# A change to a kernel

A Trainium2 kernel in raw Bass. Each change is traced through the code before it is run; then its result is given, and at the end why.

## The inputs

From the reference program:

~~~python
kernel_name = 'mk_macaron_d1_jaxref_r8_a09fb3'
_drawn_inputs = setup_inputs
def setup_inputs(seed: int=0):
    np.random.seed(seed)
    _w = jnp.asarray
    def _L0_attn_setup():
        import jax, jax.numpy as jnp
        import numpy as np
        HIDDEN = 256
        HEADS = 16
        HEAD_DIM = HIDDEN // HEADS
        NEG = -10000000000.0
        key = jax.random.key(seed)
        k1, k2, k3 = jax.random.split(key, 3)
        x = jax.random.normal(k1, (2, 256, HIDDEN), dtype=jnp.float32)
        w_qkv = jax.random.normal(k2, (HIDDEN, 3 * HIDDEN), dtype=jnp.float32) / np.sqrt(HIDDEN)
        w_out = jax.random.normal(k3, (HIDDEN, HIDDEN), dtype=jnp.float32) / np.sqrt(HIDDEN)
        return {'x': x, 'w_qkv': w_qkv, 'w_out': w_out}
    _L0_attn_in = _L0_attn_setup()
    def _L0_ffn_setup():
        import jax, jax.numpy as jnp
        import numpy as np
        B, S, H, E, I, TOPK = (1, 128, 256, 16, 128, 2)
        SCALE = 1.0
        key = jax.random.key(seed)
        k0, k1, k2, k3 = jax.random.split(key, 4)
        hidden_states = jax.random.normal(k0, (B, S, H), dtype=jnp.float32)
        gate_w = jax.random.normal(k1, (E, H), dtype=jnp.float32) * 0.02
        gate_up_proj = jax.random.normal(k2, (E, H, 2 * I), dtype=jnp.float32) / np.sqrt(H)
        down_proj = jax.random.normal(k3, (E, I, H), dtype=jnp.float32) / np.sqrt(I)
        return {'hidden_states': hidden_states, 'gate_w': gate_w, 'gate_up_proj': gate_up_proj, 'down_proj': down_proj}
    _L0_ffn_in = _L0_ffn_setup()
    _d = {'L0_attn_x': _L0_attn_in['x'], 'L0_attn_w_qkv': _L0_attn_in['w_qkv'], 'L0_attn_w_out': _L0_attn_in['w_out'], 'L0_ffn_gate_w': _L0_ffn_in['gate_w'], 'L0_ffn_gate_up_proj': _L0_ffn_in['gate_up_proj'], 'L0_ffn_down_proj': _L0_ffn_in['down_proj']}
    _x0 = _d['L0_attn_x']
    _d['L0_attn_x'] = jax.random.normal(jax.random.fold_in(jax.random.key(seed), 1), (16, 256, 256), dtype=_x0.dtype)
    del _x0
    return _d
def setup_inputs(seed=0):
    import zlib
    import numpy as np
    out = dict(_drawn_inputs(seed))
    spreads = {}
    factors = {}
    for name, (base, spread) in spreads.items():
        noise = np.random.default_rng([zlib.crc32(name.encode()), seed]).standard_normal(out[name].shape)
        drawn = base * np.exp(spread * noise) if base else spread * noise
        out[name] = jnp.asarray(drawn.astype(out[name].dtype))
    for name, factor in factors.items():
        out[name] = (out[name] * factor).astype(out[name].dtype)
    return out
~~~

## The kernel

This version passes the check below. Parts that the changes do not touch are left out, as marked.

~~~python
import concourse.bass as bass
from concourse import mybir
from contextlib import ExitStack
F32 = mybir.dt.float32
BF16 = mybir.dt.bfloat16
U32 = mybir.dt.uint32
I32 = mybir.dt.int32
ALU = mybir.AluOpType
ACT = mybir.ActivationFunctionType
AX = mybir.AxisListType
P = 128
def macaron_block(nc, x_in, w_qkv, w_out, gate_w, gate_up, down, out, stages=("ffn", "attn", "ffn")):
    B, S, H = x_in.shape
    NT = B * S // P
    HC = H // P
    E = gate_w.shape[0]
    I = down.shape[1]
    TOPK = 2
    NE_T = B * S * TOPK // P + E
    RING = 4
    NK = NE_T // RING
    LOADS = 4
    EPS = 1e-5
    HEADS, D = 16, H // 16
    NEG = -1e30
    SLOTS = 7
    VW = 32
    G = HEADS // 4
    NF = stages.count("ffn")
    x_tiles = x_in.rearrange("b (n p) h -> p (b n) h", p=P)
    out_tiles = out.rearrange("b (n p) h -> p (b n) h", p=P)
    grouped_in = nc.dram_tensor("grouped_in", [NE_T * P, H], F32).ap()
    grouped_out = nc.dram_tensor("grouped_out", [NE_T * P, H], F32).ap()
    ctx = ExitStack()
    with ctx:
        def sb(name, shape, dt=F32):
            return ctx.enter_context(nc.sbuf_tensor(name, shape, dt))
        def sem(name):
            return ctx.enter_context(nc.semaphore(name))
        bank = [ctx.enter_context(nc.psum_tensor(f"bank{i}", [P, 512], F32)) for i in range(8)]
        shared = sb("shared", [P, 4 * HEADS * S // 2])
        taken = [0]
        def lay(n, dims, **sizes):
            taken[0] += n
            assert taken[0] <= 4 * HEADS * S // 2
            return shared[:, taken[0] - n:taken[0]].rearrange(dims, **sizes)
# ... lines 47 to 68 left out
        xnT = sb("xnT", [P, 2, HC, P])
# ... lines 70 to 92 left out
        eid = sb("eid", [1, NE_T], I32)
        wqkv_sb = sb("wqkv_sb", [P, HC, 3 * H])
        wout_sb = sb("wout_sb", [P, HC, H])
        ident_b = sb("ident_b", [P, P], BF16)
# ... lines 97 to 99 left out
        anT = sb("anT", [P, HC, S])
        stack = [sb(f"stack{u}", [P, 2, HEADS, SLOTS, D], BF16) for u in range(2)]
        left = [sb(f"left{u}", [P, 2, HEADS, D]) for u in range(2)]
# ... lines 103 to 108 left out
        nmax = sb("nmax", [P, 2, P], BF16)
        nmaxT = [sb(f"nmaxT{i}", [P, S], BF16) for i in range(2)]
# ... lines 111 to 115 left out
        attT = sb("attT", [P, HC, P])
# ... lines 117 to 122 left out
        xeT = sb("xeT", [P, 2, HC, P])
# ... lines 124 to 141 left out
        pool_turn = sem("pool_turn")
# ... lines 143 to 151 left out
        at = {n: sem(f"{n}_at") for n in (
            "var_ready", "std_ready", "rstd_ready", "an_ready", "an_transposed", "anT_ready", "qk_done", "hi_ready",
            "left_ready", "mid_ready", "low_ready", "parts_copied", "highs_copied", "v_done", "v_ready",
            "fill_done", "fill_act", "fill_dve", "score_done", "max_ready", "nmax_step", "nmax_ready", "nmax_transposed",
            "nmaxT_ready", "scoreT_done", "exp_ready", "masked", "pv_done", "oT_ready", "o_transposed",
            "rsum_ready", "att_ready", "att_transposed", "attT_ready", "proj_done", "x_done")}
# ... lines 158 to 163 left out
        def link(dve, ins):
            count[0] += 1
            ins.then_inc(step, 1)
            dve.wait_ge(step, count[0])
        block = ctx.enter_context(nc.Block())
        FRONT = [("f", n) for n in ("norm", "qk0", "qk1", "v")] + [("fill", i) for i in range(8)] \
            + [("score", i) for i in range(3 * G)] + [("f", "max")]
        BACK = []
        for g in range(G):
            BACK += [("scoreT", 3 * g + i) for i in range(3)]
            if g:
                BACK += [("pv", g - 1)]
        BACK += [("pv", G - 1)] + [(n, u) for u in range(2) for n in ("untranspose", "transpose", "project")]
        def both():
            order, n = [], max(len(FRONT), len(BACK))
            for i in range(n):
                order += [(0, st) for st in FRONT[i * len(FRONT) // n:(i + 1) * len(FRONT) // n]]
                order += [(1, st) for st in BACK[i * len(BACK) // n:(i + 1) * len(BACK) // n]]
            return order
        BOTH = both()
        def batches(eng, part):
            for st in FRONT:
                part(st, 0, 0)
            for back, st in BOTH:
                part(st, 1 - back, 1 - back)
            with eng.Fori(1, B // 2) as m:
                for i in range(2):
                    for back, st in BOTH:
                        part(st, m * 2 + (i - back), (i - back) % 2)
            for st in BACK:
                part(st, B - 1, (B - 1) % 2)
        def later(eng, s, b, per, n):
            if isinstance(b, int) and per * b + n <= 0:
                return
            eng.wait_ge(s, b * per + n)
        bankA, bankB, bankC = bank[5], bank[6], bank[7]
        def fill_of(i):
            return i // 4, i // 2 % 2, i % 2 * 8, (bankA, bankB)[i % 2]
        def score_of(n):
            return (0, 4 * n, 4) if n < G else (1, 2 * (n - G), 2)
        def scoreT_of(n):
            g, i = n // 3, n % 3
            return (0, 4 * g + 2 * i, 2) if i < 2 else (1, 4 * g, 4)
        def attn_pool(pool):
            def part(st, b, p):
                kind, n = st
                if kind in ("f",) and n in ("qk0", "qk1"):
                    u = int(n[2])
                    later(pool, at["hi_ready"], b, 2, u + 1)
                    pool.sem_inc(pool_turn, 1)
                    for qk, to in ((0, 3), (1, 5)):
                        last = nc.gpsimd.tensor_copy(stack[u][:, qk, :, to:to + 2, :],
                                                     stack[u][:, qk, :, 0:1, :].broadcast_to([P, HEADS, 2, D]))
                    last.then_inc(at["highs_copied"], 1)
                if kind == "scoreT" and n % 3:
                    g, second = n // 3, n % 3 == 2
                    later(pool, at["exp_ready"], b, 3 * G, n + 1)
                    pool.sem_inc(pool_turn, 1)
                    m = (pr1 if second else pr0)[g % 2][:, :, 0:P]
                    nc.gpsimd.affine_select(out=m, in_=m, compare_op=ALU.is_ge, fill=0.0, base=0,
                                            pattern=[[0, 4], [1, P]], channel_multiplier=-1).then_inc(at["masked"], 1)
            batches(pool, part)
        def attn_tensor(pe):
            pe.wait_ge(wqkv_scaled, 1)
            pe.wait_ge(wout_loaded, 16)
            pe.wait_ge(att_consts, 5)
            def qk_product(u, b, dst):
                for c in range(HC):
                    last = nc.tensor.matmul(dst[:, :], anT[:, c, u * P:(u + 1) * P], wqkv_sb[:, c, 0:2 * H],
                                            start=(c == 0), stop=(c == HC - 1))
                last.then_inc(at["qk_done"], 1)
            def part(st, b, p):
                kind, n = st
                if st == ("f", "norm"):
                    later(pe, at["an_ready"], b, 2, 2)
                    later(pe, at["nmaxT_ready"], b, 1, 0)
                    for u in range(2):
                        for c in range(HC):
                            last = nc.tensor.transpose(bankA[:, c * S + u * P:c * S + (u + 1) * P],
                                                       an[:, u, c * P:(c + 1) * P], ident[:, :])
                    last.then_inc(at["an_transposed"], 1)
                elif st == ("f", "qk0"):
                    later(pe, at["anT_ready"], b, 1, 1)
                    later(pe, at["fill_dve"], b, 4, 0)
                    qk_product(0, b, bankB)
                elif st == ("f", "qk1"):
                    qk_product(1, b, bankA)
                elif st == ("f", "v"):
                    later(pe, at["left_ready"], b, 2, 1)
                    for u in range(2):
                        for c in range(HC):
# ... lines 255 to 271 left out
                elif kind == "score":
# ... lines 273 to 280 left out
                    diag = dst[:, :].rearrange("p (h k) -> p h k", k=w)[:, :, u * P:(u + 1) * P]
                    nc.tensor.matmul(diag, ident_b[:, :], future[:, 0:nh, :], start=False, stop=True,
                                     skip_group_check=True).then_inc(at["score_done"], 1)
                elif st == ("f", "max"):
                    later(pe, at["nmax_ready"], b, 1, 1)
                    later(pe, at["fill_act"], b, 4, 4)
                    for u in range(2):
                        last = nc.tensor.transpose(bankA[:, :].bitcast(BF16)[:, u * P:(u + 1) * P], nmax[:, u, :], ident_b[:, :])
                    last.then_inc(at["nmax_transposed"], 1)
                elif kind == "scoreT":
                    kt, h0, nh = scoreT_of(n)
# ... lines 292 to 301 left out
                elif kind == "pv":
                    later(pe, at["masked"], b, 2 * G, 2 * n + 2)
                    later(pe, at["oT_ready"], b, G, n)
                    if n == 0:
                        later(pe, at["x_done"], b, 2, 0)
                    cols = n % 2 * S
                    for kt in range(2):
                        for j in range(4):
# ... lines 310 to 332 left out
        def attn_scalar(act):
            act.wait_ge(at["var_ready"], 1)
            nc.scalar.activation(std[:, :], var[:, :], ACT.Sqrt).then_inc(at["std_ready"], 1)
            def part(st, b, p):
                kind, n = st
                if st == ("f", "norm"):
                    later(act, at["an_transposed"], b, 1, 1)
                    nc.scalar.activation(anT[:, :, :].rearrange("p c n -> p (c n)"), bankA[:, :], ACT.Copy).then_inc(at["anT_ready"], 1)
                elif kind == "f" and n in ("qk0", "qk1"):
                    u = int(n[2])
                    src = (bankB, bankA)[u]
                    later(act, at["qk_done"], b, 2, u + 1)
                    nc.scalar.activation(stack[u][:, :, :, 0, :].rearrange("p a h d -> p (a h) d"),
                                         src[:, :].rearrange("p (h d) -> p h d", d=D), ACT.Copy).then_inc(at["hi_ready"], 1)
                    later(act, at["left_ready"], b, 2, u + 1)
                    nc.scalar.activation(stack[u][:, :, :, 1, :].rearrange("p a h d -> p (a h) d"),
                                         left[u][:, :, :, :].rearrange("p a h d -> p (a h) d"), ACT.Copy).then_inc(at["mid_ready"], 1)
                elif kind == "fill" and n % 2 == 0:
                    u, qk, h0, src = fill_of(n)
                    later(act, at["fill_done"], b, 8, n + 1)
                    dst = (qT, kT)[qk][p]
                    nc.scalar.activation(dst[:, h0:h0 + 8, u * P:(u + 1) * P],
                                         src[:, :].bitcast(BF16)[0:SLOTS * D, :].rearrange("p (h n) -> p h n", n=P),
                                         ACT.Copy).then_inc(at["fill_act"], 1)
                elif st == ("f", "max"):
                    later(act, at["nmax_transposed"], b, 1, 1)
                    nc.scalar.activation(nmaxT[p][:, :], bankA[:, :].bitcast(BF16)[:, 0:S], ACT.Copy).then_inc(at["nmaxT_ready"], 1)
                elif kind == "scoreT":
                    kt, h0, nh = scoreT_of(n)
                    g = n // 3
                    later(act, at["scoreT_done"], b, 3 * G, n + 1)
                    if n % 3 == 0:
                        later(act, at["pv_done"], b, G, g - 1)
                    dst = pr1[g % 2][:, :, :] if kt else pr0[g % 2][:, h0 % 4:h0 % 4 + 2, :]
                    nc.scalar.activation(dst.rearrange("p h n -> p (h n)"), bank[n % 3][:, :], ACT.Exp).then_inc(at["exp_ready"], 1)
                elif kind == "transpose":
                    later(act, at["att_transposed"], b, 2, n + 1)
                    nc.scalar.activation(attT[:, :, :].rearrange("p c n -> p (c n)"), bankC[:, 0:H], ACT.Copy).then_inc(at["attT_ready"], 1)
            batches(act, part)
        def attn_vector(dve):
            layernorm_scale(dve, at)
            def split(u, b):
                src = (bankB, bankA)[u]
                later(dve, at["hi_ready"], b, 2, u + 1)
                nc.vector.tensor_tensor(left[u][:, :, :, :].rearrange("p a h d -> p (a h) d"),
                                        src[:, :].rearrange("p (h d) -> p h d", d=D),
                                        stack[u][:, :, :, 0, :].rearrange("p a h d -> p (a h) d"), ALU.subtract)\
                    .then_inc(at["left_ready"], 1)
            def split_low(u, b):
                later(dve, at["mid_ready"], b, 2, u + 1)
                nc.vector.tensor_tensor(stack[u][:, :, :, 2, :].rearrange("p a h d -> p (a h) d"),
                                        left[u][:, :, :, :].rearrange("p a h d -> p (a h) d"),
                                        stack[u][:, :, :, 1, :].rearrange("p a h d -> p (a h) d"), ALU.subtract)\
                    .then_inc(at["low_ready"], 1)
                later(dve, at["low_ready"], b, 2, u + 1)
                for qk, to in ((0, 5), (1, 3)):
                    last = nc.vector.tensor_copy(stack[u][:, qk, :, to:to + 2, :], stack[u][:, qk, :, 1:3, :])
                last.then_inc(at["parts_copied"], 1)
            def part(st, b, p):
                kind, n = st
                if st == ("f", "norm"):
                    later(dve, at["an_transposed"], b, 1, 0)
                    for u in range(2):
                        normalise(an[:, u, :], b * 2 + u).then_inc(at["an_ready"], 1)
                elif st == ("f", "qk0"):
                    split(0, b)
                elif st == ("f", "qk1"):
                    split(1, b)
                    split_low(0, b)
                elif st == ("f", "v"):
                    later(dve, at["v_done"], b, 1, 1)
                    nc.vector.tensor_copy(v_sb[p][:, :, :, 0:D], bankB[:, :].rearrange("p (u h d) -> p u h d", u=2, d=D))\
                        .then_inc(at["v_ready"], 1)
                    split_low(1, b)
                elif kind == "fill" and n % 2 == 1:
                    u, qk, h0, src = fill_of(n)
                    later(dve, at["fill_done"], b, 8, n + 1)
                    dst = (qT, kT)[qk][p]
                    nc.vector.tensor_copy(dst[:, h0:h0 + 8, u * P:(u + 1) * P],
                                          src[:, :].bitcast(BF16)[0:SLOTS * D, :].rearrange("p (h n) -> p h n", n=P))\
                        .then_inc(at["fill_dve"], 1)
                elif kind == "score":
                    u, h0, nh = score_of(n)
                    later(dve, at["score_done"], b, 3 * G, n + 1)
                    nc.vector.tensor_reduce(mx[:, u, h0:h0 + nh], bank[3 + n % 2][:, :].rearrange("p (h k) -> p h k", h=nh),
                                            AX.X, ALU.max).then_inc(at["max_ready"], 1)
                elif st == ("f", "max"):
                    later(dve, at["max_ready"], b, 3 * G, 3 * G)
                    nc.vector.tensor_scalar(nmax[:, :, 0:HEADS], mx[:, :, :], -1.0, None, ALU.mult).then_inc(at["nmax_step"], 1)
                    later(dve, at["nmax_step"], b, 3, 1)
                    nc.vector.scalar_tensor_tensor(out=nleft[:, :, :], in0=mx[:, :, :], scalar=-1.0, in1=nmax[:, :, 0:HEADS],
                                                   op0=ALU.mult, op1=ALU.subtract).then_inc(at["nmax_step"], 1)
                    later(dve, at["nmax_step"], b, 3, 2)
                    nc.vector.tensor_copy(nmax[:, :, HEADS:2 * HEADS], nleft[:, :, :]).then_inc(at["nmax_step"], 1)
                    later(dve, at["nmax_step"], b, 3, 3)
                    nc.vector.tensor_tensor(nmax[:, :, 2 * HEADS:3 * HEADS], nleft[:, :, :], nmax[:, :, HEADS:2 * HEADS],
                                            ALU.subtract).then_inc(at["nmax_ready"], 1)
                elif kind == "pv":
                    later(dve, at["pv_done"], b, G, n + 1)
                    nc.vector.tensor_copy(oT[:, n, :], bankC[:, n % 2 * S:(n % 2 + 1) * S]).then_inc(at["oT_ready"], 1)
                elif kind == "untranspose":
                    later(dve, at["o_transposed"], b, 2, n + 1)
                    o = bankC[:, :].rearrange("p (h d) -> p h d", d=VW)
                    nc.vector.reciprocal(rsum[:, :], o[:, :, D]).then_inc(at["rsum_ready"], 1)
                    later(dve, at["rsum_ready"], b, 2, n + 1)
                    nc.vector.tensor_tensor(att[:, :].rearrange("p (h d) -> p h d", d=D), o[:, :, 0:D],
                                            rsum[:, :].unsqueeze(2).broadcast_to([P, HEADS, D]), ALU.mult).then_inc(at["att_ready"], 1)
                elif kind == "project":
                    later(dve, at["proj_done"], b, 2, n + 1)
                    t = b * 2 + n
                    nc.vector.tensor_tensor(x_sb[:, t, :], bankC[:, 0:H], x_sb[:, t, :], ALU.add).then_inc(at["x_done"], 1)
                    later(dve, at["x_done"], b, 2, n + 1)
                    row_stats(t)
            batches(dve, part)
        def ffn_sync(sp, f):
            s = ffn[f]
            def load(r, k):
                sp.dma_start(xe[:, r, :], grouped_in[bass.ds((k * RING + r) * P, P), :]).then_inc(s["xe_loaded"][r], 16)
            def store(r, k):
                sp.wait_ge(s["ye_ready"], k * RING + r + 1)
                sp.dma_start(grouped_out[bass.ds((k * RING + r) * P, P), :], ye[:, r, :]).then_inc(s["ye_stored"][r], 16)
            for r in range(RING):
                sp.wait_ge(s["scattered"][r], 16 * TOPK * NT // RING)
            for r in range(RING):
                load(r, 0)
            with sp.Fori(0, NK - 1) as k:
                for r in range(RING):
                    store(r, k)
                    sp.wait_ge(s["xe_transposed"], k * RING + r + 1)
                    load(r, k + 1)
            for r in range(RING):
                store(r, NK - 1)
        @block.sync
        def _(sp):
            step_ = NT // LOADS
            for c in range(LOADS):
                sp.dma_start(x_sb[:, c * step_:(c + 1) * step_, :], x_tiles[:, c * step_:(c + 1) * step_, :]).then_inc(x_loaded[c], 16)
            for g in range(0, E, 4):
                if g == 4:
                    sp.dma_start(wqkv_sb[:, :, :], w_qkv.rearrange("(c p) f -> p c f", p=P)).then_inc(wqkv_loaded, 16)
                    sp.dma_start(wout_sb[:, :, :], w_out.rearrange("(c p) f -> p c f", p=P)).then_inc(wout_loaded, 16)
                for c in range(HC):
                    sp.dma_start(wgu_sb[:, g:g + 4, c, :],
                                 gate_up[g:g + 4, c * P:(c + 1) * P, :].rearrange("e p f -> p e f")).then_inc(wgu_loaded, 16)
                sp.dma_start(wd_sb[:, g:g + 4, :], down[g:g + 4].rearrange("e i h -> i e h")).then_inc(wd_loaded, 16)
            for n, st in enumerate(stages):
                if st == "ffn":
                    ffn_sync(sp, stages[:n].count("ffn"))
            s = ffn[NF - 1]
            with sp.Fori(0, NT // 2) as k:
                sp.wait_ge(s["x_done"], k * 2 + 2)
                sp.dma_start(out_tiles[:, bass.ds(k * 2, 2), :], x_sb[:, bass.ds(k * 2, 2), :]).then_inc(stored, 16)
            sp.wait_ge(stored, 16 * (NT // 2))
        def ffn_pool(pool, f):
            s = ffn[f]
# ... lines 488 to 548 left out
        def ffn_tensor(pe, f):
# ... lines 550 to 568 left out
            nc.tensor.matmul(bank[3][:, :], tri[:, :], picks_v, start=True, stop=True)
            nc.tensor.matmul(bank[4][:, :], ones[:, :], picks_v, start=True, stop=True).then_inc(s["counts_done"], 1)
            def transpose_in(r, k, loaded):
                u = r % 2
                j = k * RING + r
                pe.wait_ge(s["xe_loaded"][r], 16 * loaded)
                for c in range(HC):
                    last = nc.tensor.transpose(bank[u][:, c * P:(c + 1) * P], xe[:, r, c * P:(c + 1) * P], ident[:, :])
                last.then_inc(s["xe_transposed"], 1)
            def gate_up_mm(r, j, e):
                u = r % 2
                pe.wait_ge(s["xeT_ready"], j + 1)
                for c in range(HC):
                    last = nc.tensor.matmul(bank[2 + u][:, 0:2 * I], xeT[:, u, c, :], wgu_sb[:, e, c, :],
                                            start=(c == 0), stop=(c == HC - 1))
                last.then_inc(s["gu_done"], 1)
            def transpose_hid(r, j):
                u = r % 2
                pe.wait_ge(s["hid_ready"], j + 1)
                nc.tensor.transpose(bank[4 + u][:, 0:P], hid[:, u, :], ident[:, :]).then_inc(s["hid_transposed"], 1)
            def down_mm(u, j, e):
                pe.wait_ge(s["hidT_ready"], j + 1)
                nc.tensor.matmul(bank[6 + u][:, 0:H], hidT[:, u, :], wd_sb[:, e, :], start=True, stop=True).then_inc(s["down_done"], 1)
            pe.wait_ge(s["eid_ready"], 1)
            if f == 0:
                pe.wait_ge(wgu_loaded, 16 * HC * (E // 4))
                pe.wait_ge(wd_loaded, 16 * (E // 4))
            def rounds(k, before, after):
                e = [pe.value_load(eid[0:1, bass.ds(k * RING + r, 1)], min_val=0, max_val=E - 1) for r in range(RING)]
                for r in range(RING):
                    j = k * RING + r
                    gate_up_mm(r, j, e[r])
                    if after or r < RING - 1:
                        n = (r + 1) % RING
                        transpose_in(n, k + (r + 1) // RING, k + (r + 1) // RING + 1)
                    if before or r > 0:
                        down_mm((r + 1) % 2, j - 1, e_prev[0] if r == 0 else e[r - 1])
                    transpose_hid(r, j)
                return e[RING - 1]
            transpose_in(0, 0, 1)
            e_prev = [None]
            rounds_first = rounds(0, False, True)
            with pe.Fori(1, NK - 1) as k:
                e_prev[0] = pe.value_load(eid[0:1, bass.ds(k * RING - 1, 1)], min_val=0, max_val=E - 1)
                rounds(k, True, True)
            e_prev[0] = pe.value_load(eid[0:1, bass.ds((NK - 1) * RING - 1, 1)], min_val=0, max_val=E - 1)
            e_last = rounds(NK - 1, True, False)
            down_mm((RING - 1) % 2, NE_T - 1, e_last)
        @block.tensor
        def _(pe):
            pe.wait_ge(consts, 8)
            pe.wait_ge(gw_loaded, 16)
            for c in range(HC):
                last = nc.tensor.transpose(bank[7][:, c * E:(c + 1) * E], gw_sb[:, c * P:(c + 1) * P], ident[0:E, 0:E])
            last.then_inc(gwT_made, 1)
            pe.wait_ge(gwT_ready, 1)
            for n, st in enumerate(stages):
                if st == "ffn":
                    ffn_tensor(pe, stages[:n].count("ffn"))
                else:
                    attn_tensor(pe)
        def ffn_scalar(act, f):
            s = ffn[f]
            act.wait_ge(s["var_ready"], 1)
            nc.scalar.activation(std[:, :], var[:, :], ACT.Sqrt).then_inc(s["std_ready"], 1)
            with act.Fori(0, NT // 2) as k:
                for u in range(2):
                    act.wait_ge(s["xn_transposed"], k * 2 + u + 1)
                    nc.scalar.activation(xnT[:, u, :, :].rearrange("p c n -> p (c n)"), bank[u][:, 0:H],
                                         ACT.Copy).then_inc(s["xnT_ready"], 1)
            act.wait_ge(s["logits_done"], NT)
            nc.scalar.activation(prob[:, :, :].rearrange("p t e -> p (t e)"), bank[2][:, :], ACT.Sigmoid).then_inc(s["prob_ready"], 1)
            def evac_in(u, j):
                act.wait_ge(s["xe_transposed"], j + 1)
                nc.scalar.activation(xeT[:, u, :, :].rearrange("p c n -> p (c n)"), bank[u][:, 0:H],
                                     ACT.Copy).then_inc(s["xeT_ready"], 1)
            def silu_gate(u, j):
                act.wait_ge(s["gu_done"], j + 1)
                nc.scalar.activation(silu[:, u, :], bank[2 + u][:, 0:I], ACT.Silu).then_inc(s["silu_ready"], 1)
            evac_in(0, 0)
            with act.Fori(0, NK - 1) as k:
                for r in range(RING):
                    silu_gate(r % 2, k * RING + r)
                    evac_in((r + 1) % 2, k * RING + r + 1)
            for r in range(RING):
                silu_gate(r % 2, (NK - 1) * RING + r)
                if r < RING - 1:
                    evac_in((r + 1) % 2, (NK - 1) * RING + r + 1)
        @block.scalar
        def _(act):
            act.dma_start(gw_sb[:, :], gate_w).then_inc(gw_loaded, 16)
            act.wait_ge(zero_set, 1)
            gz = grouped_in.rearrange("(n p r) h -> n p (r h)", p=P, r=8)
            for n in range(NE_T // 8):
                act.dma_start(gz[n], zeros[:, :]).then_inc(zero_filled, 16)
            for n, st in enumerate(stages):
                if st == "ffn":
                    ffn_scalar(act, stages[:n].count("ffn"))
                else:
                    attn_scalar(act)
        def row_stats(t):
            return nc.vector.bn_stats(stats[:, t, :], x_sb[:, t, :])
# ... lines 671 to 686 left out
        def normalise(dst, t):
            return nc.vector.tensor_scalar(dst, x_sb[:, t, :], mean[:, bass.ds(t, 1)], rstd[:, bass.ds(t, 1)],
                                           ALU.subtract, ALU.mult)
        def flat(a):
            return a[:, :, :].rearrange("p a b -> p (a b)")
        def over_e(v):
            return v[:, :].unsqueeze(2).broadcast_to([P, NT, E])
        def ffn_vector(dve, f):
# ... lines 695 to 755 left out
            with dve.Fori(1, NT // RING) as k:
                for r in range(RING):
                    dve.wait_ge(s["scattered"][r], k * (16 * TOPK))
                    dispatch(r, k * RING + r, k)
            def gated(u, j):
                dve.wait_ge(s["silu_ready"], j + 1)
                nc.vector.tensor_tensor(hid[:, u, :], bank[2 + u][:, I:2 * I], silu[:, u, :], ALU.mult).then_inc(s["hid_ready"], 1)
            def evac_hid(u, j):
                dve.wait_ge(s["hid_transposed"], j + 1)
                nc.vector.tensor_copy(hidT[:, u, :], bank[4 + u][:, 0:P]).then_inc(s["hidT_ready"], 1)
            def evac_out(r, j, k, wait):
                dve.wait_ge(s["down_done"], j + 1)
                if wait:
                    dve.wait_ge(s["ye_stored"][r], k * 16)
                nc.vector.tensor_copy(ye[:, r, :], bank[6 + r % 2][:, 0:H]).then_inc(s["ye_ready"], 1)
            def expert_round(k, first_round):
                for r in range(RING):
                    j = k * RING + r
                    gated(r % 2, j)
                    if r > 0:
                        evac_out(r - 1, j - 1, k, not first_round)
                    elif not first_round:
                        evac_out(RING - 1, j - 1, k - 1, True) if (not isinstance(k, int) or k > 1) else evac_out(RING - 1, j - 1, 0, False)
                    evac_hid(r % 2, j)
            expert_round(0, True)
            expert_round(1, False)
            with dve.Fori(2, NK) as k:
                expert_round(k, False)
            evac_out(RING - 1, NE_T - 1, NK - 1, True)
            def fetch(r, t):
                nc.vector.tensor_copy(idx[r][0][:, :], slot[:, t, 0:1])
                nc.vector.tensor_copy(idx[r][1][:, :], slot[:, t, 1:2]).then_inc(s["idx_ready"], 1)
            def combine(r, t, k):
# ... lines 789 to 792 left out
                nc.vector.scalar_tensor_tensor(out=x_sb[:, t, :], in0=got[r][1][:, :], scalar=weight[:, t, 1:2],
                                               in1=mix[:, :], op0=ALU.mult, op1=ALU.add).then_inc(s["x_done"], 1)
                dve.wait_ge(s["x_done"], t + 1)
                if f < NF - 1:
                    row_stats(t)
# ... lines 798 to 807 left out
        def _(dve):
            dve.wait_ge(gwT_made, 1)
            nc.vector.tensor_copy(gwT[:, :, :].rearrange("p c e -> p (c e)"), bank[7][:, 0:HC * E]).then_inc(gwT_ready, 1)
            dve.wait_ge(consts, 8)
            dve.wait_ge(wqkv_loaded, 16)
            nc.vector.tensor_scalar(wqkv_sb[:, :, 0:H], wqkv_sb[:, :, 0:H], 1.0 / float(D) ** 0.5, None, ALU.mult)\
                .then_inc(wqkv_scaled, 1)
            for n, st in enumerate(stages):
                if st == "ffn":
                    ffn_vector(dve, stages[:n].count("ffn"))
                else:
                    attn_vector(dve)
_INS = ["L0_attn_x", "L0_attn_w_qkv", "L0_attn_w_out", "L0_ffn_gate_w", "L0_ffn_gate_up_proj", "L0_ffn_down_proj"]
def kernel(**inputs):
# ... lines 822 to 826 left out
    for name in _INS:
        a = _np.ascontiguousarray(inputs[name])
        arrays[f"in_{name}_dram"] = a
        args.append(nc.dram_tensor(f"in_{name}_dram", a.shape, mybir.dt.from_np(a.dtype), kind="ExternalInput").ap())
    shape = arrays["in_L0_attn_x_dram"].shape
    args.append(nc.dram_tensor("out_0_dram", shape, F32, kind="ExternalOutput").ap())
# ... lines 833 to 836 left out
~~~

## The check

Each version is built for the chip and then run in the instruction-level simulator with its race detector on. The run must end, and the outputs must be finite and agree with the reference within bounds. A version can fail by a data race, a semaphore race, a deadlock, NaN or inf, wrong values, a read of memory that it has not written, or a refusal by the build. The simulator fills memory that was never written with NaN and refuses most reads of bytes that still belong to an earlier tile. The race detector takes semaphore waits and drains, with what follows from them, as order. Queue order serves between TensorE's matmuls and transposes, except in the row-tile case below; on another engine it does not order a compute instruction's write after an earlier compute instruction's read, whatever the distance. It also counts as data races, when nothing orders them, two engines on one PSUM bank and 32-partition quadrant, reads included; two matmuls from different row tiles of one tiling mode into one bank and quadrant; and two Pool instructions in which different Q7 cores both read or both write the same 16 partitions, the cores being counted from each operand's start partition. A wait on an engine's compute instruction covers its earlier compute instructions. Most reads of SBUF or PSUM bytes last written under another tensor's name are refused, padding included.

## Change 1, to the kernel above

~~~diff
--- before.py
+++ after.py
@@ -165,22 +165,25 @@
             count[0] += 1
             ins.then_inc(step, 1)
             dve.wait_ge(step, count[0])
+        def later(eng, s, b, per, n):
+            if isinstance(b, int) and per * b + n <= 0:
+                return
+            eng.wait_ge(s, b * per + n)
+        def exists(j):
+            return not isinstance(j, int) or 0 <= j < NE_T
         block = ctx.enter_context(nc.Block())
-        FRONT = [("f", n) for n in ("norm", "qk0", "qk1", "v")] + [("fill", i) for i in range(8)] \
-            + [("score", i) for i in range(3 * G)] + [("f", "max")]
-        BACK = []
-        for g in range(G):
-            BACK += [("scoreT", 3 * g + i) for i in range(3)]
-            if g:
-                BACK += [("pv", g - 1)]
-        BACK += [("pv", G - 1)] + [(n, u) for u in range(2) for n in ("untranspose", "transpose", "project")]
-        def both():
-            order, n = [], max(len(FRONT), len(BACK))
-            for i in range(n):
-                order += [(0, st) for st in FRONT[i * len(FRONT) // n:(i + 1) * len(FRONT) // n]]
-                order += [(1, st) for st in BACK[i * len(BACK) // n:(i + 1) * len(BACK) // n]]
-            return order
-        BOTH = both()
+        F, T, PV, FILL, SCORE = "front", "scoreT", "pv", "fill", "score"
+        UN, TR, PR = "untranspose", "transpose", "project"
+        BOTH = [(0, (F, "norm")), (0, (F, "qk0")), (1, (F, "max")), (0, (F, "qk1")),
+                (1, (T, 0)), (1, (T, 1)), (0, (F, "v")), (1, (T, 2)), (1, (T, 3)), (0, (FILL, 0)), (0, (FILL, 1)),
+                (1, (T, 4)), (0, (FILL, 2)), (1, (PV, 0)), (0, (FILL, 3)), (1, (T, 5)), (0, (FILL, 4)), (1, (T, 6)),
+                (0, (FILL, 5)), (1, (PV, 1)), (0, (FILL, 6)), (1, (T, 7)), (0, (FILL, 7)), (1, (T, 8)), (0, (SCORE, 0)),
+                (1, (T, 9)), (0, (SCORE, 1)), (1, (PV, 2)), (0, (SCORE, 2)), (1, (T, 10)), (0, (SCORE, 3)), (1, (T, 11)),
+                (0, (SCORE, 4)), (0, (SCORE, 5)), (1, (PV, 3)), (0, (SCORE, 6)), (1, (UN, 0)), (0, (SCORE, 7)),
+                (1, (TR, 0)), (0, (SCORE, 8)), (1, (PR, 0)), (0, (SCORE, 9)), (1, (UN, 1)), (0, (SCORE, 10)),
+                (1, (TR, 1)), (0, (SCORE, 11)), (1, (PR, 1))]
+        FRONT = [st for back, st in BOTH if not back]
+        BACK = [st for back, st in BOTH if back]
         def batches(eng, part):
             for st in FRONT:
                 part(st, 0, 0)
@@ -192,10 +195,6 @@
                         part(st, m * 2 + (i - back), (i - back) % 2)
             for st in BACK:
                 part(st, B - 1, (B - 1) % 2)
-        def later(eng, s, b, per, n):
-            if isinstance(b, int) and per * b + n <= 0:
-                return
-            eng.wait_ge(s, b * per + n)
         bankA, bankB, bankC = bank[5], bank[6], bank[7]
         def fill_of(i):
             return i // 4, i // 2 % 2, i % 2 * 8, (bankA, bankB)[i % 2]
@@ -207,14 +206,6 @@
         def attn_pool(pool):
             def part(st, b, p):
                 kind, n = st
-                if kind in ("f",) and n in ("qk0", "qk1"):
-                    u = int(n[2])
-                    later(pool, at["hi_ready"], b, 2, u + 1)
-                    pool.sem_inc(pool_turn, 1)
-                    for qk, to in ((0, 3), (1, 5)):
-                        last = nc.gpsimd.tensor_copy(stack[u][:, qk, :, to:to + 2, :],
-                                                     stack[u][:, qk, :, 0:1, :].broadcast_to([P, HEADS, 2, D]))
-                    last.then_inc(at["highs_copied"], 1)
                 if kind == "scoreT" and n % 3:
                     g, second = n // 3, n % 3 == 2
                     later(pool, at["exp_ready"], b, 3 * G, n + 1)
@@ -234,7 +225,7 @@
                 last.then_inc(at["qk_done"], 1)
             def part(st, b, p):
                 kind, n = st
-                if st == ("f", "norm"):
+                if st == ("front", "norm"):
                     later(pe, at["an_ready"], b, 2, 2)
                     later(pe, at["nmaxT_ready"], b, 1, 0)
                     for u in range(2):
@@ -242,13 +233,13 @@
                             last = nc.tensor.transpose(bankA[:, c * S + u * P:c * S + (u + 1) * P],
                                                        an[:, u, c * P:(c + 1) * P], ident[:, :])
                     last.then_inc(at["an_transposed"], 1)
-                elif st == ("f", "qk0"):
+                elif st == ("front", "qk0"):
                     later(pe, at["anT_ready"], b, 1, 1)
                     later(pe, at["fill_dve"], b, 4, 0)
                     qk_product(0, b, bankB)
-                elif st == ("f", "qk1"):
+                elif st == ("front", "qk1"):
                     qk_product(1, b, bankA)
-                elif st == ("f", "v"):
+                elif st == ("front", "v"):
                     later(pe, at["left_ready"], b, 2, 1)
                     for u in range(2):
                         for c in range(HC):
@@ -281,7 +272,7 @@
                     diag = dst[:, :].rearrange("p (h k) -> p h k", k=w)[:, :, u * P:(u + 1) * P]
                     nc.tensor.matmul(diag, ident_b[:, :], future[:, 0:nh, :], start=False, stop=True,
                                      skip_group_check=True).then_inc(at["score_done"], 1)
-                elif st == ("f", "max"):
+                elif st == ("front", "max"):
                     later(pe, at["nmax_ready"], b, 1, 1)
                     later(pe, at["fill_act"], b, 4, 4)
                     for u in range(2):
@@ -335,28 +326,32 @@
             nc.scalar.activation(std[:, :], var[:, :], ACT.Sqrt).then_inc(at["std_ready"], 1)
             def part(st, b, p):
                 kind, n = st
-                if st == ("f", "norm"):
+                if st == ("front", "norm"):
                     later(act, at["an_transposed"], b, 1, 1)
-                    nc.scalar.activation(anT[:, :, :].rearrange("p c n -> p (c n)"), bankA[:, :], ACT.Copy).then_inc(at["anT_ready"], 1)
-                elif kind == "f" and n in ("qk0", "qk1"):
+                    nc.scalar.copy(anT[:, :, :].rearrange("p c n -> p (c n)"), bankA[:, :]).then_inc(at["anT_ready"], 1)
+                elif kind == "front" and n in ("qk0", "qk1"):
                     u = int(n[2])
                     src = (bankB, bankA)[u]
                     later(act, at["qk_done"], b, 2, u + 1)
-                    nc.scalar.activation(stack[u][:, :, :, 0, :].rearrange("p a h d -> p (a h) d"),
-                                         src[:, :].rearrange("p (h d) -> p h d", d=D), ACT.Copy).then_inc(at["hi_ready"], 1)
+                    nc.scalar.copy(stack[u][:, :, :, 0, :].rearrange("p a h d -> p (a h) d"),
+                                         src[:, :].rearrange("p (h d) -> p h d", d=D)).then_inc(at["hi_ready"], 1)
+                    later(act, at["hi_ready"], b, 2, u + 1)
+                    for qk, to in ((0, 3), (1, 5)):
+                        last = nc.scalar.copy(stack[u][:, qk, :, to:to + 2, :],
+                                              stack[u][:, qk, :, 0:1, :].broadcast_to([P, HEADS, 2, D]))
+                    last.then_inc(at["highs_copied"], 1)
                     later(act, at["left_ready"], b, 2, u + 1)
-                    nc.scalar.activation(stack[u][:, :, :, 1, :].rearrange("p a h d -> p (a h) d"),
-                                         left[u][:, :, :, :].rearrange("p a h d -> p (a h) d"), ACT.Copy).then_inc(at["mid_ready"], 1)
+                    nc.scalar.copy(stack[u][:, :, :, 1, :].rearrange("p a h d -> p (a h) d"),
+                                         left[u][:, :, :, :].rearrange("p a h d -> p (a h) d")).then_inc(at["mid_ready"], 1)
                 elif kind == "fill" and n % 2 == 0:
                     u, qk, h0, src = fill_of(n)
                     later(act, at["fill_done"], b, 8, n + 1)
                     dst = (qT, kT)[qk][p]
-                    nc.scalar.activation(dst[:, h0:h0 + 8, u * P:(u + 1) * P],
-                                         src[:, :].bitcast(BF16)[0:SLOTS * D, :].rearrange("p (h n) -> p h n", n=P),
-                                         ACT.Copy).then_inc(at["fill_act"], 1)
-                elif st == ("f", "max"):
+                    nc.scalar.copy(dst[:, h0:h0 + 8, u * P:(u + 1) * P],
+                                         src[:, :].bitcast(BF16)[0:SLOTS * D, :].rearrange("p (h n) -> p h n", n=P)).then_inc(at["fill_act"], 1)
+                elif st == ("front", "max"):
                     later(act, at["nmax_transposed"], b, 1, 1)
-                    nc.scalar.activation(nmaxT[p][:, :], bankA[:, :].bitcast(BF16)[:, 0:S], ACT.Copy).then_inc(at["nmaxT_ready"], 1)
+                    nc.scalar.copy(nmaxT[p][:, :], bankA[:, :].bitcast(BF16)[:, 0:S]).then_inc(at["nmaxT_ready"], 1)
                 elif kind == "scoreT":
                     kt, h0, nh = scoreT_of(n)
                     g = n // 3
@@ -367,7 +362,7 @@
                     nc.scalar.activation(dst.rearrange("p h n -> p (h n)"), bank[n % 3][:, :], ACT.Exp).then_inc(at["exp_ready"], 1)
                 elif kind == "transpose":
                     later(act, at["att_transposed"], b, 2, n + 1)
-                    nc.scalar.activation(attT[:, :, :].rearrange("p c n -> p (c n)"), bankC[:, 0:H], ACT.Copy).then_inc(at["attT_ready"], 1)
+                    nc.scalar.copy(attT[:, :, :].rearrange("p c n -> p (c n)"), bankC[:, 0:H]).then_inc(at["attT_ready"], 1)
             batches(act, part)
         def attn_vector(dve):
             layernorm_scale(dve, at)
@@ -390,16 +385,16 @@
                 last.then_inc(at["parts_copied"], 1)
             def part(st, b, p):
                 kind, n = st
-                if st == ("f", "norm"):
+                if st == ("front", "norm"):
                     later(dve, at["an_transposed"], b, 1, 0)
                     for u in range(2):
                         normalise(an[:, u, :], b * 2 + u).then_inc(at["an_ready"], 1)
-                elif st == ("f", "qk0"):
+                elif st == ("front", "qk0"):
                     split(0, b)
-                elif st == ("f", "qk1"):
+                elif st == ("front", "qk1"):
                     split(1, b)
                     split_low(0, b)
-                elif st == ("f", "v"):
+                elif st == ("front", "v"):
                     later(dve, at["v_done"], b, 1, 1)
                     nc.vector.tensor_copy(v_sb[p][:, :, :, 0:D], bankB[:, :].rearrange("p (u h d) -> p u h d", u=2, d=D))\
                         .then_inc(at["v_ready"], 1)
@@ -416,7 +411,7 @@
                     later(dve, at["score_done"], b, 3 * G, n + 1)
                     nc.vector.tensor_reduce(mx[:, u, h0:h0 + nh], bank[3 + n % 2][:, :].rearrange("p (h k) -> p h k", h=nh),
                                             AX.X, ALU.max).then_inc(at["max_ready"], 1)
-                elif st == ("f", "max"):
+                elif st == ("front", "max"):
                     later(dve, at["max_ready"], b, 3 * G, 3 * G)
                     nc.vector.tensor_scalar(nmax[:, :, 0:HEADS], mx[:, :, :], -1.0, None, ALU.mult).then_inc(at["nmax_step"], 1)
                     later(dve, at["nmax_step"], b, 3, 1)
@@ -455,13 +450,17 @@
                 sp.wait_ge(s["scattered"][r], 16 * TOPK * NT // RING)
             for r in range(RING):
                 load(r, 0)
-            with sp.Fori(0, NK - 1) as k:
-                for r in range(RING):
-                    store(r, k)
-                    sp.wait_ge(s["xe_transposed"], k * RING + r + 1)
-                    load(r, k + 1)
-            for r in range(RING):
-                store(r, NK - 1)
+            def turn(k, rs):
+                for r in rs:
+                    if exists(k * RING + r + RING):
+                        sp.wait_ge(s["xe_transposed"], k * RING + r + 1)
+                        load(r, k + 1)
+                    if exists(k * RING + r - 2):
+                        store((r - 2) % RING, k if r >= 2 else k - 1)
+            turn(0, range(RING))
+            with sp.Fori(1, NK - 1) as k:
+                turn(k, range(RING))
+            turn(NK - 1, range(RING + 2))
         @block.sync
         def _(sp):
             step_ = NT // LOADS
@@ -582,38 +581,41 @@
                     last = nc.tensor.matmul(bank[2 + u][:, 0:2 * I], xeT[:, u, c, :], wgu_sb[:, e, c, :],
                                             start=(c == 0), stop=(c == HC - 1))
                 last.then_inc(s["gu_done"], 1)
-            def transpose_hid(r, j):
-                u = r % 2
+            def transpose_hid(u, j):
                 pe.wait_ge(s["hid_ready"], j + 1)
                 nc.tensor.transpose(bank[4 + u][:, 0:P], hid[:, u, :], ident[:, :]).then_inc(s["hid_transposed"], 1)
             def down_mm(u, j, e):
                 pe.wait_ge(s["hidT_ready"], j + 1)
+                later(pe, s["ye_ready"], j, 1, -1)
                 nc.tensor.matmul(bank[6 + u][:, 0:H], hidT[:, u, :], wd_sb[:, e, :], start=True, stop=True).then_inc(s["down_done"], 1)
             pe.wait_ge(s["eid_ready"], 1)
             if f == 0:
                 pe.wait_ge(wgu_loaded, 16 * HC * (E // 4))
                 pe.wait_ge(wd_loaded, 16 * (E // 4))
-            def rounds(k, before, after):
-                e = [pe.value_load(eid[0:1, bass.ds(k * RING + r, 1)], min_val=0, max_val=E - 1) for r in range(RING)]
-                for r in range(RING):
+            expert = [pe.alloc_register(f"expert{r}_f{f}") for r in range(RING)]
+            def read_expert(j, r):
+                pe.reg_load(expert[r], eid[0:1, bass.ds(j, 1)])
+            def expert_of(r):
+                return pe.snap(expert[r % RING], min_val=0, max_val=E - 1)
+            def steps(k, rs):
+                for r in rs:
                     j = k * RING + r
-                    gate_up_mm(r, j, e[r])
-                    if after or r < RING - 1:
-                        n = (r + 1) % RING
-                        transpose_in(n, k + (r + 1) // RING, k + (r + 1) // RING + 1)
-                    if before or r > 0:
-                        down_mm((r + 1) % 2, j - 1, e_prev[0] if r == 0 else e[r - 1])
-                    transpose_hid(r, j)
-                return e[RING - 1]
+                    if exists(j + 1):
+                        transpose_in((r + 1) % RING, k + (r + 1) // RING, k + (r + 1) // RING + 1)
+                    if exists(j):
+                        gate_up_mm(r, j, expert_of(r))
+                    if exists(j + 1):
+                        read_expert(j + 1, (r + 1) % RING)
+                    if exists(j - 1):
+                        transpose_hid((r - 1) % 2, j - 1)
+                    if exists(j - 2):
+                        down_mm(r % 2, j - 2, expert_of(r - 2))
             transpose_in(0, 0, 1)
-            e_prev = [None]
-            rounds_first = rounds(0, False, True)
+            read_expert(0, 0)
+            steps(0, range(RING))
             with pe.Fori(1, NK - 1) as k:
-                e_prev[0] = pe.value_load(eid[0:1, bass.ds(k * RING - 1, 1)], min_val=0, max_val=E - 1)
-                rounds(k, True, True)
-            e_prev[0] = pe.value_load(eid[0:1, bass.ds((NK - 1) * RING - 1, 1)], min_val=0, max_val=E - 1)
-            e_last = rounds(NK - 1, True, False)
-            down_mm((RING - 1) % 2, NE_T - 1, e_last)
+                steps(k, range(RING))
+            steps(NK - 1, range(RING + 2))
         @block.tensor
         def _(pe):
             pe.wait_ge(consts, 8)
@@ -634,26 +636,25 @@
             with act.Fori(0, NT // 2) as k:
                 for u in range(2):
                     act.wait_ge(s["xn_transposed"], k * 2 + u + 1)
-                    nc.scalar.activation(xnT[:, u, :, :].rearrange("p c n -> p (c n)"), bank[u][:, 0:H],
-                                         ACT.Copy).then_inc(s["xnT_ready"], 1)
+                    nc.scalar.copy(xnT[:, u, :, :].rearrange("p c n -> p (c n)"), bank[u][:, 0:H]).then_inc(s["xnT_ready"], 1)
             act.wait_ge(s["logits_done"], NT)
             nc.scalar.activation(prob[:, :, :].rearrange("p t e -> p (t e)"), bank[2][:, :], ACT.Sigmoid).then_inc(s["prob_ready"], 1)
             def evac_in(u, j):
                 act.wait_ge(s["xe_transposed"], j + 1)
-                nc.scalar.activation(xeT[:, u, :, :].rearrange("p c n -> p (c n)"), bank[u][:, 0:H],
-                                     ACT.Copy).then_inc(s["xeT_ready"], 1)
+                nc.scalar.copy(xeT[:, u, :, :].rearrange("p c n -> p (c n)"), bank[u][:, 0:H]).then_inc(s["xeT_ready"], 1)
             def silu_gate(u, j):
                 act.wait_ge(s["gu_done"], j + 1)
                 nc.scalar.activation(silu[:, u, :], bank[2 + u][:, 0:I], ACT.Silu).then_inc(s["silu_ready"], 1)
+            nc.scalar.preload_act_table(ACT.Silu)
             evac_in(0, 0)
             with act.Fori(0, NK - 1) as k:
                 for r in range(RING):
+                    evac_in((r + 1) % 2, k * RING + r + 1)
                     silu_gate(r % 2, k * RING + r)
-                    evac_in((r + 1) % 2, k * RING + r + 1)
             for r in range(RING):
-                silu_gate(r % 2, (NK - 1) * RING + r)
                 if r < RING - 1:
                     evac_in((r + 1) % 2, (NK - 1) * RING + r + 1)
+                silu_gate(r % 2, (NK - 1) * RING + r)
         @block.scalar
         def _(act):
             act.dma_start(gw_sb[:, :], gate_w).then_inc(gw_loaded, 16)
@@ -763,25 +764,24 @@
             def evac_hid(u, j):
                 dve.wait_ge(s["hid_transposed"], j + 1)
                 nc.vector.tensor_copy(hidT[:, u, :], bank[4 + u][:, 0:P]).then_inc(s["hidT_ready"], 1)
-            def evac_out(r, j, k, wait):
+            def evac_out(r, j, k):
                 dve.wait_ge(s["down_done"], j + 1)
-                if wait:
-                    dve.wait_ge(s["ye_stored"][r], k * 16)
+                later(dve, s["ye_stored"][r], k, 16, 0)
                 nc.vector.tensor_copy(ye[:, r, :], bank[6 + r % 2][:, 0:H]).then_inc(s["ye_ready"], 1)
-            def expert_round(k, first_round):
-                for r in range(RING):
+            def expert_round(k, rs):
+                for r in rs:
                     j = k * RING + r
-                    gated(r % 2, j)
-                    if r > 0:
-                        evac_out(r - 1, j - 1, k, not first_round)
-                    elif not first_round:
-                        evac_out(RING - 1, j - 1, k - 1, True) if (not isinstance(k, int) or k > 1) else evac_out(RING - 1, j - 1, 0, False)
-                    evac_hid(r % 2, j)
-            expert_round(0, True)
-            expert_round(1, False)
-            with dve.Fori(2, NK) as k:
-                expert_round(k, False)
-            evac_out(RING - 1, NE_T - 1, NK - 1, True)
+                    if exists(j - 1):
+                        evac_hid((r - 1) % 2, j - 1)
+                    if exists(j):
+                        gated(r % 2, j)
+                    if exists(j - 2):
+                        evac_out((r - 2) % RING, j - 2, k - 1 if r < 2 else k)
+            expert_round(0, range(RING))
+            expert_round(1, range(RING))
+            with dve.Fori(2, NK - 1) as k:
+                expert_round(k, range(RING))
+            expert_round(NK - 1, range(RING + 2))
             def fetch(r, t):
                 nc.vector.tensor_copy(idx[r][0][:, :], slot[:, t, 0:1])
                 nc.vector.tensor_copy(idx[r][1][:, :], slot[:, t, 1:2]).then_inc(s["idx_ready"], 1)
~~~

### Trace

1. Hunks in the diff's order.
- `later` moves up, and `exists(j)` is added (true for loop expressions).
- `FRONT`/`BACK`/`both()` become a hand-written `BOTH`, with `FRONT` and `BACK` filtered from it. The kind "f" becomes "front". All four attention engines walk this list.
- Pool loses the high copies (`stack[u]` slots 3:5 and 5:7, `highs_copied`). ScalarE gains them.
- ScalarE Copy activations become `nc.scalar.copy` on the same operands.
- `ffn_sync`: loads and stores are skewed (`xe`, `ye`, `xe_transposed`, `ye_ready`).
- `ffn_tensor`: steps are skewed, expert registers are added, and `down_mm` gains a wait on `ye_ready`. Banks 0 to 7 are involved.
- `ffn_scalar`: `evac_in` moves before `silu_gate`, and `preload_act_table` is added.
- `ffn_vector`: the expert rounds are skewed over `hid`, `hidT` and `ye`.

2. FFN counts. B=16 and S=256, so NE_T = 4096*2/128 + 16 = 80 and NK = 20. In loops k = 1..18, j+1 is at most 76 and j-2 at least 2, so `exists` returning true for expressions is right. The tail `turn(19, range(6))` has j = 76..81. Its loads need j+4 < 80 and never issue, and its stores have j-2 = 74..79. Here r=5 gives slot (5-2)%4 = 3 and k = 19, so tile 79. The indices agree.

3. PE step j runs `transpose_in` of j+1, `gate_up_mm` of j, `transpose_hid` of j-1, then `down_mm` of j-2. Is bank[(j+1)%2] free when `transpose_in` writes it? Its reader was `evac_in` of j-1, and `gate_up_mm(j-1)` already waited `xeT_ready` >= j. In step 0, bank[1] has the earlier xnT copies as readers; the PE waits after them lie in left-out lines. ScalarE reaches `evac_in(0,0)` only after `logits_done` >= NT, and the logits use xnT, but the ordering line itself is not shown, so nothing is rested on it.

4. The other FFN banks and buffers.
- Bank[2+u] at j: `transpose_hid` of j-2, in step j-1, waited `hid_ready` >= j-1, and `gated` itself follows `silu_ready`.
- Bank[4+u] for j-1: `down_mm` of j-3 waited `hidT_ready` >= j-2, which covers its reader.
- Bank[6+u] for j-2: the new `later(pe, s["ye_ready"], j, 1, -1)` demands j-3, so `evac_out` of j-4 is done.
- `hidT` on VectorE: `evac_hid(j-1)` follows `evac_out(j-3)`, which waited `down_done` >= j-2.
- `hid`: `gated(j)` follows `evac_hid(j-2)`, which waited `hid_transposed`.
- `xeT`: `evac_in(j+1)` follows `silu_gate(j-1)`, which waited `gu_done` >= j.
- `ye`: tile k'*4+r' waits `ye_stored[r']` >= 16*k', the stores of its earlier rounds.

5. Does the FFN cycle? SP step j waits for the transpose of j (PE step j-1), then stores j-2 (VectorE step j, PE step j). PE step j needs load j+1, which SP issued in step j-3. ScalarE step j needs the transpose of j+1, the first thing in PE step j, and `gate_up_mm(j)` needs `evac_in(j)` from ScalarE step j-1. All of these advance.

6. Expert registers: at step j the live experts are j-2, j-1, j and j+1, in four different registers modulo 4. `read_expert(j+1)` replaces j-3, which `down_mm` used in step j-1. `snap` is taken at each use, so no stale value is reused.

7. High copies on ScalarE: `later(act, at["hi_ready"], b, 2, u + 1)` orders the slot 0 write before the read, a wait a read-after-write on one engine should have. Slots 3:7 are disjoint from slots 1 and 2. The output [P, 16, 2, 16] is SBUF bf16, legal for ScalarE. For the next batch, `qk_product(0)` waits `fill_dve` >= 4b, behind all fills of the old batch that VectorE evacuates; the fill's own waits are left out.

8. The hand-written order. T 0..11, PV 0..3, fills 0..7, scores 0..11 and the UN/TR/PR pairs each occur once. The entry `(1, (F, "max"))` carries back = 1, so "max" left `FRONT` and is the first entry of `BACK`. Thus "max" of batch b now runs after "norm" and "qk0" of batch b+1, where it used to end batch b's front.

9. Which waits depended on the old place? PE "norm" still has, as an unchanged line, `later(pe, at["nmaxT_ready"], b, 1, 0)`. The first FRONT pass has b=0: 1*0+0 <= 0, so it returns with no wait. Batch 0 then goes through norm, qk0, qk1, v, fills and scores, with no "max".

10. The BOTH pass follows with `part(st, 1 - back, 1 - back)`. Its first entry is "norm" with b=1, so PE waits `nmaxT_ready` >= 1. The increment is ScalarE's "max" copy into `nmaxT[p]`, behind `later(act, at["nmax_transposed"], b, 1, 1)`. `nmax_transposed` comes from PE's "max" for b=0, the third entry of the pass and behind the blocked "norm" in PE's own stream. Could another engine free it?

11. ScalarE in the same pass stands first at "norm" b=1, waiting `an_transposed` >= 2, which PE's blocked "norm" would give; its own "max" b=0 is behind that. VectorE can normalise batch 1 into `an` (`an_transposed` >= 1 holds) and then stops at split(0) for `hi_ready` >= 3. Pool waits for `exp_ready`. The printed lines hold one increment of `nmaxT_ready`, on ScalarE. PE needs ScalarE's "max" and that needs PE's "max" behind PE's own wait: a closed cycle.

12. Is anything met sooner? The FFN stage and batch 0's front traced clean on the printed lines. A doubt before the stop, beside the left-out lines, is the builder's handling of `preload_act_table`, `reg_load` and `snap`. The cycle does not depend on timing. The forecast is that the run halts at the start of the second attention batch, with PE waiting for `nmaxT_ready` to reach 1: a deadlock.

Verdict before the run: it deadlocks (chance of passing: 3 in 100).

### Result

The version deadlocked.

~~~text
DeadlockException: Deadlock detected!
simulate(): machine quiescent with 37 timeline(s) still parked — deadlock:
  core 0 I-1441: parked on SemWait { wait: SyncWait { sync_type: semaphore, id: 140, ant_name: Some("nmaxT_ready_at"), wait_mode: sem_ge_imm, wait_value: Some(1), wait_reg: None }, receive_overhead_ns: 29 }
  core 0 I-205: parked on SemWait { wait: SyncWait { sync_type: semaphore, id: 223, ant_name: Some("scattered0_f1"), wait_mode: sem_ge_imm, wait_value: Some(256), wait_reg: None }, receive_overhead_ns: 0 }
  core 0 I-3378: parked on SemWait { wait: SyncWait { sync_type: semaphore, id: 121, ant_name: Some("an_transposed_at"), wait_mode: sem_ge_imm, wait_value: Some(2), wait_reg: None }, receive_overhead_ns: 8 }
[cut]
~~~

## Trying a fix

Steps 9 to 11 found it: I-1441 is PE's "norm" of batch 1 awaiting nmaxT_ready_at 1, and I-3378 fits ScalarE's an_transposed_at 2. "norm" must await the even fills' readers of bankA instead; qk1, now following "max", must await nmaxT_ready.

~~~diff
--- before.py
+++ after.py
@@ -228,5 +228,5 @@
                 if st == ("front", "norm"):
                     later(pe, at["an_ready"], b, 2, 2)
-                    later(pe, at["nmaxT_ready"], b, 1, 0)
+                    later(pe, at["fill_act"], b, 4, 0)
                     for u in range(2):
                         for c in range(HC):
@@ -239,4 +239,5 @@
                     qk_product(0, b, bankB)
                 elif st == ("front", "qk1"):
+                    later(pe, at["nmaxT_ready"], b, 1, 0)
                     qk_product(1, b, bankA)
                 elif st == ("front", "v"):
~~~

Every wait now points back in BOTH: fill_act reaches 4b before "norm" of b, and "max" of b-1 stands before qk1 of b. bankA passes from fills to "norm", through anT_ready to "max", then through nmaxT_ready to qk1, each after its reader. The final BACK keeps its fill_act wait in "max". The risk is a left-out line of fill, score or scoreT that relied on the old place of "max"; the wait in qk1 still precedes scoreT 0 in BOTH. Chance of passing: 88 in 100.

The patched version passed the check.

The pass confirms that the cycle is gone and no second fault followed; the patched version was not run on a chip. The patch cures the fault. It keeps the new order. The wait added to qk1 is needed: qk1 writes bankA, which ScalarE's "max" copy reads, and no other printed wait of the patched version orders the two. "must await the even fills' readers" names a needed order, but the `fill_act` hunk was not tested alone, and left-out score waits may already supply it.

## Why change 1 failed

A wait whose only increment depends on a later instruction of the same queue never ends; this comes from the code and the message, and a chip's PE would wait at it too. Before the change "max" ended `FRONT`, so on PE it preceded the next batch's "norm", and that stage's wait on `nmaxT_ready` needed no later PE instruction.

The trace in hindsight. The forecast was right. Steps 8 to 11 decide the case and hold. Step 3 left bank[1]'s first reuse to left-out lines, and step 7 left the fill's waits there. The patched version, whose edits leave those parts alone, settles both under the check, along with step 12's doubt about `preload_act_table`, `reg_load` and `snap`.

To carry over. When a software-pipelined stage is moved to the other side of the batch boundary, recompute each wait of the stages it now follows, at the first batch whose threshold is above zero, and check that the increment does not depend on a later instruction in the same engine's queue. Then find the next writer of each buffer that the moved stage uses, and see that it is ordered after the stage's last reader.
